# A change to a kernel

A Trainium2 kernel in Tile. Each change is traced through the code before it is run; then its result is given, and at the end why.

## The inputs

From the reference program:

~~~python
kernel_name = 'mk_adaln_d1_jaxref_r4_69b49a'
~~~

The reference program's inputs, by name, type and shape:

~~~text
L0_attn_out: float32 [4, 2048, 256]
L0_attn_Ww: float32 [256, 256]
L0_attn_Wr: float32 [256, 256]
L0_attn_decay: float32 [4]
L0_attn_log_alpha: float32 [4]
L0_ffn_w1_w: float32 [1024, 256]
L0_ffn_w1_s: float32 [1024]
L0_ffn_w2_w: float32 [1024, 256]
L0_ffn_w2_s: float32 [1024]
L0_ffn_h1_w: float32 [1024, 1024]
L0_ffn_h1_s: float32 [1024]
L0_ffn_h2_w: float32 [1024, 1024]
L0_ffn_h2_s: float32 [1024]
L0_ffn_w3_w: float32 [256, 1024]
L0_ffn_w3_s: float32 [256]
L0_c: float32 [4, 256]
L0_wmod: float32 [256, 1536]
~~~

## The kernel

This version passes the check below.

~~~python
from contextlib import ExitStack, contextmanager
import numpy as np
import concourse.bass as bass
import concourse.tile as tile
from concourse import mybir
from concourse._compat import with_exitstack
F32 = mybir.dt.float32
FR = mybir.dt.float32r
BF = mybir.dt.bfloat16
U16 = mybir.dt.uint16
I32 = mybir.dt.int32
AF = mybir.ActivationFunctionType
ALU = mybir.AluOpType
AX = mybir.AxisListType
PSUM = bass.MemoryType.PSUM
DRAM = bass.MemoryType.DRAM
P = 128
C = 64
K = 32
IDENT = 0
KEPT = 128
DIFF, STRICT, PROW, TAIL = (KEPT + n for n in (0, 64, 128, 192))
NCONST = KEPT + 193
def constants():
    i = np.arange(P)
    t = (i % C)[:, None]
    col = np.arange(C)[None, :]
    out = np.zeros((P, NCONST), np.float32)
    out[:, IDENT:IDENT + P] = np.eye(P)
    out[:, DIFF:DIFF + C] = np.maximum(col - t, 0)
    out[:, STRICT:STRICT + C] = col > t
    out[:, PROW:PROW + C] = np.arange(C)
    out[:, TAIL] = C - 1 - i % C
    return out
def over(ap, dim, n):
    shape = list(ap.shape)
    shape.insert(dim, n)
    return ap.unsqueeze(dim).to_broadcast(shape)
class Engine:
    def __init__(self, eng):
        self.eng, self.last = eng, None
    def __getattr__(self, name):
        make = getattr(self.eng, name)
        def call(*args, **kwargs):
            made = make(*args, **kwargs)
            self.last = made.ins
            return made
        return call
@with_exitstack
def adaln_block_kernel(ctx: ExitStack, tc: tile.TileContext, x_in, ww, wr, decay, log_alpha, w1, w2, h1, h2, w3, scol,
                       s3, c_t, wmod, consts, out):
    nc = tc.nc
    B, T, D = x_in.shape
    H = decay.shape[0]
    HID = w1.shape[1]
    NK, NH = D // P, HID // P
    NS = T // C
    NP = NS // 2
    N = 2 * B * C
    EPS = 1e-5
    pe, dve, act, pool, sp = (Engine(e) for e in (nc.tensor, nc.vector, nc.scalar, nc.gpsimd, nc.sync))
    engines = (pe, dve, act, pool, sp)
    @contextmanager
    def stage():
        with ExitStack() as stack:
            for e in engines:
                if e.last is not None:
                    stack.enter_context(tc.issue_after(e.last))
            yield
    cp = ctx.enter_context(tc.tile_pool(name="const", bufs=1))
    ps2 = ctx.enter_context(tc.tile_pool(name="ps2", bufs=2, space=PSUM))
    ps1 = ctx.enter_context(tc.tile_pool(name="ps1", bufs=1, space=PSUM))
    pf = ctx.enter_context(tc.tile_pool(name="pf", bufs=3, space=PSUM))
    dp = ctx.enter_context(tc.tile_pool(name="dram", bufs=1, space=DRAM))
    kept = cp.tile([P, KEPT], F32, name="kept")
    ident = kept[:, IDENT:IDENT + P]
    wwT = cp.tile([P, NK, D], F32, name="wwT")
    wrT = cp.tile([P, 2, NK, D], F32, name="wrT")
    sc = cp.tile([P, 4, NH], F32, name="sc")
    LT = cp.tile([P, 4, C], F32, name="LT")
    NLT = cp.tile([P, 4, C], F32, name="NLT")
    gpT = cp.tile([P, 2, C], F32, name="gpT")
    gtail = cp.tile([P, H], F32, name="gtail")
    gC = cp.tile([P, 2], F32, name="gC")
    mod = cp.tile([P, 4, 2, D], F32, name="mod")
    modT = cp.tile([P, 4, B], F32, name="modT")
    half = cp.tile([P, 8], F32, name="half")
    SA, CA, GA, GB = range(4)
    fw1 = cp.tile([P, NK, HID], FR, name="fw1")
    fw2 = cp.tile([P, NK, HID], FR, name="fw2")
    fw3 = cp.tile([P, NH, D], FR, name="fw3")
    flag = cp.tile([1, 1], I32, name="flag")
    ys = [cp.tile([P, 2, D], F32, name=f"y{n}") for n in range(6)]
    rks = [cp.tile([P, 2, D], F32, name=f"rk{n}") for n in range(2)]
    keys = [cp.tile([P, 2, 2, 2, C + 1], F32, name=f"keys{n}") for n in range(2)]
    vs = [cp.tile([P, 2, D], F32, name=f"v{n}") for n in range(2)]
    rkgs = [cp.tile([P, 2, 2, 2, C], F32, name=f"rkg{n}") for n in range(2)]
    xn0 = rkgs[0].rearrange("q p n b t -> q (p n b t)").rearrange("q (n d) -> q n d", n=2)
    wkgs = [cp.tile([P, 2, D], F32, name=f"wkg{n}") for n in range(2)]
    hid = cp.tile([P, 2, D], F32, name="hid")
    IT = cp.tile([P, 2, 8, C], F32, name="IT")
    E = cp.tile([P, 2, 8, C], F32, name="E")
    S = cp.tile([P, 2, 4, C], F32, name="S")
    U = cp.tile([P, K, K], F32, name="U")
    Z = cp.tile([P, 16, K], F32, name="Z")
    Dm = cp.tile([P, 2, 8, K], F32, name="Dm")
    d1 = dp.tile([4, 2, 8, K, K], F32, name="d1")
    d2 = dp.tile([K, 4, 2, 8, K], F32, name="d2")
    fhs = [dp.tile([NH, P, NH, P], F32, name=f"fh{n}") for n in range(2)]
    dve.memset(half, -0.5)
    pool.memset(keys[0], 0.0)
    pool.memset(S, 0.0)
    pool.memset(wkgs[0], 0.0)
    ap = ctx.enter_context(tc.tile_pool(name="att", bufs=1))
    st = ctx.enter_context(tc.tile_pool(name="stats", bufs=2))
    def move(out, in_):
        sp.dma_start(out=out, in_=in_)
    def heads(t):
        return t.rearrange("q n (a d) -> q (n a) d", d=C)
    def load(s):
        for b in range(2):
            move(out=ys[s % 6][C * b:C * b + C], in_=x_in[b::2, s * C:(s + 1) * C, :].rearrange("q t d -> t q d"))
    def moments(x):
        mv = st.tile([P, 2, 2], F32, tag="mv", name="mv")
        for n in range(2):
            bs = st.tile([P, 6], F32, tag="bs", name="bs")
            dve.bn_stats(bs, x[:, n, :])
            dve.bn_aggr(mv[:, n, :], bs)
        rs = st.tile([P, 2], F32, tag="rs", name="rs")
        dve.tensor_scalar(rs, mv[:, :, 1], EPS, None, ALU.add)
        pool.tensor_tensor(rs, rs, half[:, 0:2], ALU.pow)
        return mv, rs
    def local_hidden(s, hid):
        x = ys[s % 6]
        mv, rs = moments(x)
        for n in range(2):
            dve.scalar_tensor_tensor(hid[:, n, :], x[:, n, :], mv[:, n, 0:1], mod[:, CA, n, :], ALU.subtract, ALU.mult)
        for n in range(2):
            dve.scalar_tensor_tensor(hid[:, n, :], hid[:, n, :], rs[:, n:n + 1], mod[:, SA, n, :], ALU.mult, ALU.add)
        sq = ap.tile([P, 2, D], F32, tag="sq", name="sq")
        act.activation(sq, hid, AF.Square)
        return sq
    def local_sizes(sq):
        rn = st.tile([P, 8], F32, tag="rn", name="rn")
        dve.tensor_reduce(rn, heads(sq), AX.X, ALU.add)
        dve.tensor_scalar(rn, rn, 1e-24, None, ALU.max)
        pool.tensor_tensor(rn, rn, half, ALU.pow)
        return rn
    def local_units(s, hid, rn):
        pool.tensor_tensor(heads(rks[s % 2]), heads(hid), over(rn, 2, C), ALU.mult)
    def local_residual(s, hid):
        x = ys[s % 6]
        t = ap.tile([P, 2, D], F32, tag="tmp", name="gh")
        pool.tensor_tensor(t, hid, mod[:, GA], ALU.mult)
        pool.tensor_tensor(x, x, t, ALU.add)
    def local_keys(s, hid):
        key, rk = keys[s % 2], rks[s % 2]
        tp = ps2.tile([P, 2, 2, 2, P], F32, tag="a2", name="tp")
        for a, src in enumerate((hid, rk)):
            for p in range(2):
                for n in range(2):
                    pe.transpose(tp[:, a, p, n, :], src[:, n, p * P:(p + 1) * P], ident)
        hT = ap.tile([P, 2, 2, P], F32, tag="hT", name="hT")
        act.copy(hT[:, :, 0, :], tp[:, 0, :, 0, :])
        act.copy(hT[:, :, 1, :].rearrange("q p (b t) -> q p b t", t=C)[:, :, ::-1, :],
                 tp[:, 0, :, 1, :].rearrange("q p (b t) -> q p b t", t=C))
        k4, old = (t.rearrange("q p n b t -> q (p n b) t") for t in (key, keys[1 - s % 2]))
        if s > 0:
            dve.tensor_copy(k4[:, :, 0:1], old[:, :, C:C + 1])
        act.copy(k4[:, :, 1:C + 1], tp[:, 1].rearrange("q p n (b t) -> q (p n b) t", t=C))
        return hT
    def local_reads(s):
        pool.tensor_tensor(rkgs[s % 2].rearrange("q p n b t -> q p (n b) t"),
                           keys[s % 2].rearrange("q p n b t -> q p (n b) t")[:, :, :, 1:C + 1], over(gpT, 2, 4), ALU.mult)
    def local_shift(s):
        rk, wkg = rks[s % 2], wkgs[s % 2]
        for b in range(2):
            if s > 0:
                move(out=wkg[C * b:C * b + 1], in_=rks[1 - s % 2][C * b + C - 1:C * b + C])
            move(out=wkg[C * b + 1:C * b + C], in_=rk[C * b:C * b + C - 1])
    def local_writes(s):
        w4 = wkgs[s % 2].rearrange("q n (a d) -> q n a d", d=C)
        pool.tensor_tensor(w4, w4, over(over(gtail, 1, 2), 3, C), ALU.mult)
    def local_values(s, hT):
        vp = ps1.tile([P, 2, D], F32, tag="a1", name="vp")
        for n in range(2):
            for k in range(NK):
                pe.matmul(vp[:, n, :], lhsT=hT[:, k, n, :], rhs=wwT[:, k, :], start=k == 0, stop=k == NK - 1)
        act.copy(vs[s % 2], vp)
    def local_grams():
        Gs = []
        for i in range(2):
            G = ps2.tile([P, 2, 2, 256], F32, tag="a2", name="G")
            Gs.append(G)
            for p in range(2):
                for n in range(2):
                    for h in range(2):
                        r = slice(C * h, C * h + C)
                        for b in range(2):
                            pe.matmul(G[C * b:C * b + C, h, p, n * (C + 1):(n + 1) * (C + 1)],
                                      lhsT=keys[i][r, p, n, b, 0:C], rhs=keys[i][r, p, n, b, :], start=True, stop=True)
        def masked(to, i, at, by):
            g4 = Gs[i].rearrange("q h p m -> q (h p) m")[:, :, 0:2 * (C + 1)].rearrange("q a (n t) -> q a n t", t=C + 1)
            dve.tensor_tensor(to[:, i].rearrange("q (a n) t -> q a n t", n=2), g4[:, :, :, at:at + C], over(by, 2, 2),
                              ALU.mult)
        for i in range(2):
            masked(E, i, 0, NLT)
        for b in range(2):
            for k in range(2):
                r = slice(C * b + K * k, C * b + K * k + K)
                move(out=d1[2 * b + k].rearrange("s u j i -> j (s u) i"),
                     in_=E.rearrange("q s u i -> q (s u) i")[r, :, K * k:K * k + K])
        for g in range(2):
            move(out=U[C * g:C * g + C], in_=d1.rearrange("x s u j i -> (x s u) j i"))
        for i in range(2):
            masked(IT, i, 1, LT)
        pool.memset(Z, 0.0)
        diag = Z.rearrange("q c i -> q (c i)")
        for g in range(2):
            pool.memset(diag[C * g:C * g + C, g::K + 2], 1.0)
    def local_inverse(j):
        n, w = j // 2 + 1, K - 1 - j
        t = ap.tile([P, 16, K], F32, tag="zt", name="zt")
        dve.tensor_tensor(t[:, 0:n, 0:w], Z[:, 0:n, j:j + 1].to_broadcast([P, n, w]), over(U[:, j, j + 1:K], 1, n),
                          ALU.mult)
        dve.tensor_tensor(Z[:, 0:n, j + 1:K], Z[:, 0:n, j + 1:K], t[:, 0:n, 0:w], ALU.add)
    def local_blocks():
        dst = d2.rearrange("(c g) x s u i -> g (x s u) c i", g=2)
        for g in range(2):
            move(out=dst[g], in_=Z[C * g:C * g + C])
        E4 = E.rearrange("q s (a n) i -> q (s a) n i", n=2)
        for b in range(2):
            for k in range(2):
                for n in range(2):
                    r = slice(C * (b ^ n) + K * k, C * (b ^ n) + K * k + K)
                    move(out=E4[r, :, n, K * k:K * k + K],
                         in_=d2[:, 2 * b + k].rearrange("j s (a n) i -> j (s a) n i", n=2)[:, :, n, :])
    def local_diagonal():
        E4, D4 = (t.rearrange("q s (a n) i -> q (s a) n i", n=2) for t in (E, Dm))
        dve.transpose(D4[:, :, 0, :], E4[:, :, 0, 0:K])
        for b in range(2):
            dve.transpose(D4[C * b:C * b + K, :, 1, :], E4[C * (1 - b):C * (1 - b) + K, :, 1, 0:K])
    def local_merge1():
        yp = ps2.tile([P, 2, 512], F32, tag="a2", name="yp")
        for i in range(2):
            for u in range(8):
                for b in range(2):
                    a, e, n, m = C * b, C * (b ^ u % 2), u % 2, (4 * i + u // 2) * K
                    pe.matmul(yp[e + K:e + C, n, m:m + K], lhsT=E[a:a + K, i, u, K:C], rhs=Dm[a:a + K, i, u, :],
                              start=True, stop=True)
        Y = ap.tile([P, 2, 8, K], F32, tag="Y", name="Y")
        for b in range(2):
            r = slice(C * b + K, C * b + C)
            act.copy(Y.rearrange("q s (a n) i -> q n (s a) i", n=2)[r],
                     yp[r, :, 0:8 * K].rearrange("q n (a i) -> q n a i", i=K))
        return Y
    def local_merge2(Y):
        ep = ps1.tile([P, 2, 8, K], F32, tag="a1", name="ep")
        for i in range(2):
            for u in range(8):
                for b in range(2):
                    a = C * b
                    pe.matmul(ep[a:a + K, i, u, :], lhsT=Y[a + K:a + C, i, u, :], rhs=E[a + K:a + C, i, u, K:C],
                              start=True, stop=True)
        for b in range(2):
            r = slice(C * b, C * b + K)
            act.copy(E[r, :, :, K:C], ep[r])
    UNITS = [(p, n, h, b) for p in range(2) for n in range(2) for h in range(2) for b in range(2)]
    BY_NH = [(p, n, h, b) for p in range(2) for b in range(2) for n in range(2) for h in range(2)]
    BY_NB = [(p, n, h, b) for p in range(2) for h in range(2) for n in range(2) for b in (1, 0)]
    def at(p, h):
        return slice(P * p + C * h, P * p + C * h + C)
    def rec_state(s):
        key, rkg, v = keys[s % 2], rkgs[s % 2], vs[s % 2]
        R = ps2.tile([P, 2, 512], F32, tag="a2", name="R")
        O = ps2.tile([P, 2, 512], F32, tag="a2", name="O")
        for p, n, h, b in UNITS:
            r, m = slice(C * h, C * h + C), (2 * n + p) * C
            e = C * (b ^ n)
            pe.matmul(R[e:e + C, h, m:m + C], lhsT=key[r, p, n, b, 0:C], rhs=S[r, b, 2 * p + n, :], start=True, stop=True)
        for p, n, h, b in BY_NH:
            r, o, m = slice(C * h, C * h + C), C * (h ^ n), (2 * p + b) * C
            pe.matmul(O[o:o + C, n, m:m + C], lhsT=S[r, b, 2 * p + n, :], rhs=rkg[r, p, n, b, :], start=True, stop=True)
        by = "q n (p h e) -> q h (n p) e"
        dve.tensor_tensor(v.rearrange(by, p=2, h=2), v.rearrange(by, p=2, h=2),
                          R[:, :, 0:256].rearrange("q h (m e) -> q h m e", e=C), ALU.subtract)
        oT = ap.tile([P, 4, 2, C], F32, tag="oT", name="oT")
        act.copy(oT.rearrange("q (p n) b t -> q n p (b t)", n=2), O[:, :, 0:256].rearrange("q n (p c) -> q n p c", p=2))
        return oT
    def rec_values(s):
        v = vs[s % 2]
        V = ps2.tile([P, 2, 512], F32, tag="a2", name="V")
        for p, n, h, b in BY_NB:
            q, e, u = slice(C * b, C * b + C), C * (b ^ n), 4 * h + 2 * p + n
            pe.matmul(V[q, n, at(p, h)], lhsT=E[e:e + C, s % 2, u, :], rhs=v[e:e + C, n, at(p, h)], start=True, stop=True)
        vn = ap.tile([P, 2, D], F32, tag="vn", name="vn")
        act.copy(vn, V[:, :, 0:D])
        return vn
    def rec_update(s, vn, oT):
        wkg = wkgs[s % 2]
        new = ps2.tile([P, 2, 2, 256], F32, tag="a2", name="new")
        OI, SS = new[:, :, 0, :], new[:, :, 1, :]
        for p, n, h, b in UNITS:
            q, m = slice(C * b, C * b + C), (2 * p + n) * C
            pe.matmul(SS[C * h:C * h + C, b, m:m + C], lhsT=wkg[q, n, at(p, h)], rhs=vn[q, n, at(p, h)],
                      start=True, stop=True)
        for p, n, h, b in UNITS:
            q, o, u, m = slice(C * b, C * b + C), C * (h ^ n), 4 * h + 2 * p + n, (2 * p + n) * C
            pe.matmul(OI[o:o + C, b, m:m + C], lhsT=vn[q, n, at(p, h)], rhs=IT[q, s % 2, u, :], start=True, stop=True)
        for p in range(2):
            m = slice(2 * p, 2 * p + 2)
            dve.scalar_tensor_tensor(S[:, :, m, :].rearrange("q b m e -> q b (m e)"),
                                     S[:, :, m, :].rearrange("q b m e -> q b (m e)"), gC[:, p:p + 1],
                                     SS[:, :, p * P:(p + 1) * P], ALU.mult, ALU.add)
        new4 = OI.rearrange("q b (m t) -> q m b t", t=C)
        if oT is None:
            oT = ap.tile([P, 4, 2, C], F32, tag="oT", name="oT")
            dve.tensor_copy(oT, new4)
        else:
            dve.tensor_tensor(oT, new4, oT, ALU.add)
        return oT
    def rec_out(s, oT):
        y = ys[s % 6]
        ap_ = ps1.tile([P, 2, D], F32, tag="a1", name="ap_")
        for n in range(2):
            for p in range(2):
                pe.matmul(ap_[:, n, :], lhsT=oT[:, 2 * p + n].rearrange("q b t -> q (b t)"), rhs=wrT[:, n, p, :],
                          start=p == 0, stop=p == 1)
        t = ap.tile([P, 2, D], F32, tag="tmp", name="ga")
        dve.tensor_tensor(t, ap_, mod[:, GA], ALU.mult)
        pool.tensor_tensor(y, y, t, ALU.add)
    def split(to, a, eng=None):
        act.copy(to[0], a)
        (eng or dve).tensor_tensor(to[1], a, to[0].bitcast(F32), ALU.subtract)
    def ffn_norm(s, xn=None):
        y = ys[s % 6]
        mv, rs = moments(y)
        xn = ap.tile([P, 2, D], F32, tag="xn", name="xn") if xn is None else xn
        for n in range(2):
            dve.tensor_scalar(xn[:, n, :], y[:, n, :], mv[:, n, 0:1], rs[:, n:n + 1], ALU.subtract, ALU.mult)
        return xn
    def ffn_turn(s, xn, hs, exact):
        tp = ps1.tile([P, NK, 2, P], F32, tag="a1", name="tpf")
        for k in range(NK):
            for n in range(2):
                pe.transpose(tp[:, k, n, :], xn[:, n, k * P:(k + 1) * P], ident)
        half_ = slice(s % 2 * B * C, (s % 2 + 1) * B * C)
        hm = ap.tile([P, NK, B * C], F32, tag="hm", name="hm") if exact else hs[:, :, 0, half_]
        for k in range(NK):
            for b in range(B):
                act.activation(hm[:, k, C * b:C * b + C], tp[:, k, b // 2, C * (b % 2):C * (b % 2) + C],
                               AF.Identity, bias=modT[:, k, b:b + 1], scale=modT[:, 2 + k, b:b + 1])
        if exact:
            split([hs[:, :, 0, half_], hs[:, :, 1, half_]], hm)
    class Ffn:
        GATED, GELU, LAST = 16, 64, 8
        UNITS = GATED + GELU + LAST
        def __init__(self, g, i, hs, fp, exact):
            self.steps, self.fp, self.exact = range(2 * g, 2 * g + 2) if i is None else (2 * g + i,), fp, exact
            self.n = len(self.steps) * B * C
            self.a = hs if i is None else hs[:, :, :, i * B * C:(i + 1) * B * C]
            self.parts = 2 if exact else 1
            self.next, self.new = None, []
        def run(self):
            for o in range(NH):
                yield from self.gated(o)
            for layer in range(2):
                for o in range(NH):
                    yield from self.hidden(layer, o)
            for i in range(len(self.steps)):
                for n in range(2):
                    yield from self.last(i, n)
        def ring(self, k):
            return self.fp.tile([P, k, P], FR if self.exact else F32, tag="w", name="w", bufs=3)
        def fetch(self, src, o):
            t = self.ring(src.shape[0] // P)
            move(out=t, in_=src[:, o:o + P].rearrange("(k p) o -> p k o", p=P))
            return t
        def acts(self, o):
            if o == 0:
                self.next = self.fp.tile([P, NH, self.parts, self.n], FR if self.exact else F32, tag="act", name="act")
            to = self.next[:, o, 0, :]
            if self.exact:
                to = self.fp.tile([P, self.n], F32, tag="raw", name="raw", bufs=3)
            return to
        def done(self, o, to, eng=None):
            if self.exact:
                split([self.next[:, o, 0, :], self.next[:, o, 1, :]], to, eng)
            if o == NH - 1:
                self.a = self.next
        def product(self, ps, w, units):
            count = w.shape[1] * self.parts
            for m in range(count):
                k, i = divmod(m, self.parts)
                pe.matmul(ps, lhsT=w[:, k, :], rhs=self.a[:, k, i, :], start=m == 0, stop=m == count - 1)
                if (m + 1) * units % count == 0 and m < count - 1:
                    yield
        def gated(self, o):
            pair = []
            for w, src in ((fw1, w1), (fw2, w2)):
                ps = pf.tile([P, self.n], F32, tag="f", name="ps1")
                w = w[:, :, o * P:o * P + P] if self.exact else self.fetch(src, o * P)
                yield from self.product(ps, w, 1)
                pair.append(ps)
                if len(pair) == 1:
                    sg = self.fp.tile([P, self.n], F32, tag="sg", name="sg", bufs=2)
                    act.activation(sg, ps, AF.Silu, scale=sc[:, 0, o:o + 1])
                    yield
            to = self.acts(o)
            dve.scalar_tensor_tensor(to, pair[1], sc[:, 1, o:o + 1], sg, ALU.mult, ALU.mult)
            self.done(o, to, pool if o < NH - 2 else dve)
            yield
        def hidden(self, layer, o):
            ps = pf.tile([P, self.n], F32, tag="f", name="ps2")
            if self.exact:
                w = self.ring(NH)
                move(out=w.bitcast(F32), in_=fhs[layer][o])
            else:
                w = self.fetch((h1, h2)[layer], o * P)
            yield from self.product(ps, w, 4)
            to = self.acts(o)
            act.activation(to, ps, AF.Gelu, scale=sc[:, 2 + layer, o:o + 1])
            self.done(o, to)
            yield
        def last(self, i, n):
            if n == 0:
                self.ps = pf.tile([P, 2, D], F32, tag="f", name="ps3")
            at_ = slice((2 * i + n) * P, (2 * i + n + 1) * P)
            for d in (0,) if self.exact else range(0, D, P):
                w = fw3 if self.exact else self.fetch(w3, d)
                count = NH * self.parts
                for m in range(count):
                    k, j = divmod(m, self.parts)
                    pe.matmul(self.ps[:, n, d:d + w.shape[2]], lhsT=self.a[:, k, j, at_], rhs=w[:, k, :],
                              start=m == 0, stop=m == count - 1)
                    if d == 0 and m == count // 2 - 1:
                        yield
            end = self.steps[i] == NS - 1
            if n == 1 or end:
                m = slice(n, n + 1) if end else slice(0, 2)
                t = ap.tile([P, 2, D], F32, tag="gb", name="gb")
                dve.tensor_tensor(t[:, m], self.ps[:, m], mod[:, GB, m], ALU.mult)
                self.new.append((self.steps[i], t, m))
                if end or self.steps[i] == NS - 2:
                    self.store(dve)
            yield
        def store(self, eng):
            s, t, m = self.new.pop(0)
            y = ys[s % 6]
            eng.tensor_tensor(y[:, m], y[:, m], t[:, m], ALU.add)
            for b in range(2):
                rows = out[b::2, s * C:(s + 1) * C, :].rearrange("q t d -> t q d")
                move(out=rows[:, m], in_=y[C * b:C * b + C, m])
    with tc.tile_pool(name="setup", bufs=1) as su:
        cT = su.tile([P, NK, B], F32, name="cT")
        move(out=cT, in_=c_t.rearrange("(k p) b -> p k b", p=P))
        wmv = wmod.rearrange("(k p) o -> p k o", p=P)
        wm = [su.tile([P, NK, 2 * D], F32, name=f"wm{n}") for n in range(3)]
        move(out=wm[0], in_=wmv[:, :, 0:2 * D])
        load(0)
        dec = su.tile([P, 2, H], F32, name="dec")
        move(out=dec[:, 0, :], in_=decay.partition_broadcast(P))
        sk = su.tile([P, NCONST - KEPT], F32, name="sk")
        move(out=sk, in_=consts[:, KEPT:NCONST])
        load(1)
        move(out=kept, in_=consts[:, 0:KEPT])
        for j in (1, 2):
            move(out=wm[j], in_=wmv[:, :, 2 * j * D:2 * (j + 1) * D])
        move(out=wwT, in_=ww.rearrange("(k p) o -> p k o", p=P))
        parts = [(t, w, k) for t, w in ((fw1, w1), (fw2, w2)) for k in range(NK)]
        parts += [(fw3, w3, k) for k in range(0, NH, 4)] + [(fhs[n], w, k) for n, w in enumerate((h1, h2)) for k in range(NH)]
        staged = []
        def fetch(eng):
            t = su.tile([P, HID], F32, tag="st", name="st", bufs=16)
            _, w, k = parts[len(staged)]
            staged.append(t)
            k2 = HID // w.shape[1]
            eng.dma_start(out=t.rearrange("q (k o) -> q k o", k=k2),
                          in_=w[P * k:P * (k + k2), :].rearrange("(k p) o -> p k o", p=P))
        bad = pf.tile([1, 512], F32, tag="f", name="bad")
        ones = su.tile([P, 1], BF, name="ones")
        dve.memset(ones, 1.0)
        def inspect(n):
            to, w, k = parts[n]
            low = su.tile([P, HID], BF, tag="low", name="low", bufs=2)
            nc.scalar.copy(low, staged[n].bitcast(U16).rearrange("q (o e) -> q o e", e=2)[:, :, 0])
            for m in range(2):
                nc.tensor.matmul(bad, lhsT=ones, rhs=low[:, 512 * m:512 * m + 512], start=n == 0 and m == 0,
                          stop=n == len(parts) - 1 and m == 1)
            if w is not h1 and w is not h2:
                k2 = HID // w.shape[1]
                nc.vector.tensor_copy(to[:, k:k + k2, :].rearrange("q k o -> q (k o)"), staged[n])
        def layer(n):
            to, w, k = parts[n]
            move(out=to[:, :, k, :].rearrange("o p c -> p o c"), in_=staged[n].rearrange("q (o c) -> q o c", c=P))
        scT = su.tile([P, NK, B], F32, name="scT")
        act.activation(scT, cT, AF.Silu)
        with stage():
            for m in range(6):
                fetch(act)
        with stage():
            gam = su.tile([P, H], F32, name="gam")
            act.activation(gam, dec[:, 0, :], AF.Sigmoid)
            lg = su.tile([P, H], F32, name="lg")
            act.activation(lg, gam, AF.Ln)
        move(out=dec[:, 1, :], in_=log_alpha.partition_broadcast(P))
        move(out=wrT[:, 0], in_=wr.rearrange("(k p) o -> p k o", p=P))
        for h in range(2):
            move(out=wrT[C * (1 - h):C * (1 - h) + C, 1], in_=wr.rearrange("(k h p) o -> h p k o", h=2, p=C)[h])
        s3b = su.tile([P, D], F32, name="s3b")
        move(out=s3b, in_=s3.partition_broadcast(P))
        move(out=sc, in_=scol)
        def part(at_, n):
            return sk[:, at_ - KEPT:at_ - KEPT + n]
        scb = su.tile([P, NK, B, C], F32, name="scb")
        dve.tensor_copy(scb, over(scT, 3, C))
        def rows(n, k):
            return scb[:, k, 2 * n:2 * n + 2, :].rearrange("q b t -> q (b t)")
        for n in range(2):
            ps = pf.tile([P, 2, D], F32, tag="f", name="ps_mod")
            for k in range(NK):
                pe.matmul(ps, lhsT=rows(n, k), rhs=wm[0][:, k, :], start=k == 0, stop=k == NK - 1)
            dve.tensor_copy(mod[:, SA, n, :], ps[:, 0, :])
            dve.tensor_scalar(mod[:, CA, n, :], ps[:, 1, :], 1.0, None, ALU.add)
        lgc = su.tile([P, 2], F32, name="lgc")
        for h in range(2):
            r = slice(C * h, C * h + C)
            dve.tensor_copy(lgc[r, :], lg[r, :].rearrange("q (p h) -> q h p", h=2)[:, h, :])
        with stage():
            for p in range(2):
                for h in range(2):
                    head = 2 * p + h
                    act.activation(LT[:, 2 * h + p, :], part(DIFF, C), AF.Exp, scale=lg[:, head:head + 1])
            act.activation(gtail, lg, AF.Exp, scale=part(TAIL, 1))
            for p in range(2):
                act.activation(gpT[:, p, :], part(PROW, C), AF.Exp, scale=lgc[:, p:p + 1])
            act.activation(gC, lgc, AF.Exp, scale=float(C))
        h0, h1_ = hid, su.tile([P, 2, D], F32, name="hid1")
        rn = local_sizes(local_hidden(0, h0))
        local_units(0, h0, rn)
        with stage():
            dve.tensor_tensor(LT, LT, over(part(STRICT, C), 1, 4), ALU.mult)
            dve.tensor_scalar(NLT, LT, -1.0, None, ALU.mult)
            rn = local_sizes(local_hidden(1, h1_))
            local_units(1, h1_, rn)
            for m in range(4):
                fetch(act)
        with stage():
            hT = local_keys(0, h0)
            local_values(0, hT)
            local_shift(0)
        with stage():
            hT = local_keys(1, h1_)
            local_grams()
        with stage():
            local_values(1, hT)
            local_reads(1)
            local_shift(1)
            local_writes(0)
            local_writes(1)
            load(2)
            load(3)
            for m in range(6):
                fetch(act)
        for n in range(len(parts)):
            inspect(n)
            if len(staged) < len(parts):
                fetch(nc.scalar)
        with stage():
            for n in range(6, len(parts)):
                layer(n)
        alc = su.tile([P, 2, 2], F32, name="alc")
        with stage():
            for h in range(2):
                r = slice(C * h, C * h + C)
                for n in range(2):
                    dve.tensor_copy(alc[r, n, :], dec[r, 1, :].rearrange("q (p h) -> q h p", h=2)[:, h ^ n, :])
            act.activation(alc, alc, AF.Exp)
            for j, to in ((2, GA), (5, GB)):
                for n in range(2):
                    ps = pf.tile([P, 2, D], F32, tag="f", name="ps_mod")
                    for k in range(NK):
                        pe.matmul(ps[:, 0, :], lhsT=rows(n, k), rhs=wm[j // 2][:, k, j % 2 * D:j % 2 * D + D],
                                  start=k == 0, stop=k == NK - 1)
                    raw = su.tile([P, D], F32, tag="raw", name="raw", bufs=4)
                    act.copy(raw, ps[:, 0, :])
                    ab = su.tile([P, D], F32, tag="size", name="size", bufs=2)
                    dve.scalar_tensor_tensor(ab, raw, -1.0, raw, ALU.mult, ALU.max)
                    dve.tensor_scalar(ab, ab, 0.25, None, ALU.max)
                    dve.tensor_scalar(raw, raw, 0.0, 2.0, ALU.is_ge, ALU.mult)
                    dve.scalar_tensor_tensor(mod[:, to, n, :], raw, -1.0, ab, ALU.add, ALU.mult)
            psT = ps1.tile([P, 512], F32, tag="a1", name="ps_modT")
            for n in range(4):
                for k in range(NK):
                    at_ = 3 * D + n * P
                    pe.matmul(psT[:, n * B:n * B + B], lhsT=wm[at_ // (2 * D)][:, k, at_ % (2 * D):at_ % (2 * D) + P],
                              rhs=scT[:, k, :], start=k == 0, stop=k == NK - 1)
        with stage():
            for j in range(K - 1):
                local_inverse(j)
            local_residual(0, h0)
            local_residual(1, h1_)
        with stage():
            local_blocks()
        with stage():
            rn = local_sizes(local_hidden(2, hid))
            local_units(2, hid, rn)
            dve.tensor_tensor(mod[:, GB], mod[:, GB], over(s3b, 1, 2), ALU.mult)
            dve.tensor_copy(modT[:, 0:2, :], psT[:, 0:2 * B])
            dve.tensor_scalar(modT[:, 2:4, :], psT[:, 2 * B:4 * B], 1.0, None, ALU.add)
            for p in range(2):
                for n in range(2):
                    dve.tensor_scalar(wrT[:, n, p, :], wrT[:, n, p, :], alc[:, n, p:p + 1], None, ALU.mult)
            local_residual(2, hid)
        with stage():
            local_diagonal()
            Y = local_merge1()
        with stage():
            local_merge2(Y)
        with stage():
            vn = rec_values(0)
        with stage():
            oT = rec_update(0, vn, None)
        with stage():
            rec_out(0, oT)
            ffn_norm(0, xn0)
        some = su.tile([1, 1], F32, name="some")
        dve.tensor_reduce(some, bad, AX.X, ALU.add)
        dve.tensor_scalar(flag, some, 0.0, None, ALU.is_gt)
    val = nc.values_load(flag, min_val=0, max_val=1)
    NU = Ffn.UNITS
    FIRST = 2 * NU - Ffn.LAST
    def planned(exact, hs, fp):
        plan, had = {}, {"hs": hs}
        def add(u, what, *args, to=None):
            def do():
                got = what(*(had[a[1:]] if isinstance(a, str) else a for a in args))
                if to:
                    had[to] = got
            plan.setdefault(u, []).append(do)
        def turned(s):
            if s % 2 == 0:
                had["hs"] = new_hs(fp, exact)
            ffn_turn(s, had["xn"], had["hs"], exact)
        def later(u, n):
            for _ in range(n):
                u += 2 if u < FIRST else 1
            return u
        def recur(s, u):
            add(u, rec_values, s, to="vn")
            add(later(u, 3), rec_update, s, "=vn", "=oT", to="oT")
            add(later(u, 6), rec_out, s, "=oT")
            add(later(u, 10), ffn_norm, s, to="xn")
            add(later(u, 13), turned, s)
        def local(s, u, new=True):
            if new:
                add(u, local_hidden, s, hid, to="sq")
                add(later(u, 3), local_sizes, "=sq", to="rn")
                add(later(u, 4), local_units, s, hid, "=rn")
                add(later(u, 9), local_residual, s, hid)
            add(later(u, 7), local_shift, s)
            add(later(u, 8), local_keys, s, hid, to="hT")
            add(later(u, 11), local_values, s, "=hT")
            add(later(u, 11), local_reads, s)
            add(later(u, 12), local_writes, s)
        add(0, rec_state, 1, to="oT")
        recur(1, 8)
        local(2, -12, False)
        u = 4
        for g in range(1, NP):
            a, b = 2 * g, 2 * g + 1
            if g > 1:
                u = later(merge, 6)
                add(max(u - 18, 0), load, a)
                add(max(u + 2, 0), load, b)
                local(a, u)
                u = later(u, 11)
            local(b, u)
            add(later(u, 12), local_grams)
            u = later(u, 21)
            for j in range(K - 1):
                add(later(u, j // 2 if g == 1 else j * 2 // 3), local_inverse, j)
            u = later(u, K // 2 if g == 1 else (K - 2) * 2 // 3 + 1)
            add(u, local_blocks)
            merge = max(later(u, 11), FIRST + NU * (g - 2) + 10)
            m = merge
            add(m - 4, rec_state, a, to="oT")
            add(m - 1, local_diagonal)
            add(m, local_merge1, to="Y")
            add(later(m, 3), local_merge2, "=Y")
            recur(a, later(m, 6))
            add(later(m, 12), rec_state, b, to="oT")
            recur(b, later(m, 16))
        return plan, had
    def new_hs(fp, exact):
        return fp.tile([P, NK, 2 if exact else 1, N], FR if exact else F32, tag="hs", name="hs", bufs=1)
    def steps(exact):
        for e in engines:
            e.last = None
        with tc.tile_pool(name="ffn", bufs=2) as fp:
            hs = new_hs(fp, exact)
            with stage():
                ffn_turn(0, xn0, hs, exact)
            plan, had = planned(exact, hs, fp)
            u, f = 0, None
            for g, i in [(0, 0), (0, 1)] + [(g, None) for g in range(1, NP)]:
                before, f = f, Ffn(g, i, had["hs"], fp, exact)
                for n, _ in enumerate(f.run()):
                    if before and n == 17:
                        with stage():
                            before.store(pool)
                    if i is None and g < NP - 1 and n == NU - 2:
                        with stage():
                            f.store(pool)
                    for what in plan.pop(u, ()):
                        with stage():
                            what()
                    u += 1
            assert not plan, plan
    with tc.If(val == 0) as cmp:
        steps(True)
    with cmp.Else():
        steps(False)
def kernel(**inputs):
    import concourse.bacc as _bacc
    from concourse.bass_utils import run_bass_kernel_spmd as _run
    g = {k: np.asarray(v) for k, v in inputs.items()}
    scales = np.stack([g[f"L0_ffn_{k}_s"].reshape(-1, P) for k in ("w1", "w2", "h1", "h2")])
    given = {
        "x": g["L0_attn_out"], "ww": g["L0_attn_Ww"].T, "wr": g["L0_attn_Wr"].T, "decay": g["L0_attn_decay"],
        "log_alpha": g["L0_attn_log_alpha"], "w1": g["L0_ffn_w1_w"].T, "w2": g["L0_ffn_w2_w"].T,
        "h1": g["L0_ffn_h1_w"].T, "h2": g["L0_ffn_h2_w"].T, "w3": g["L0_ffn_w3_w"].T,
        "scol": scales.transpose(2, 0, 1), "s3": g["L0_ffn_w3_s"], "c_t": g["L0_c"].T, "wmod": g["L0_wmod"],
        "consts": constants(),
    }
    nc = _bacc.Bacc("TRN2", target_bir_lowering=False, num_devices=1)
    arrays, args = {}, []
    for name, a in given.items():
        a = np.ascontiguousarray(a)
        arrays[f"in_{name}_dram"] = a
        args.append(nc.dram_tensor(f"in_{name}_dram", a.shape, mybir.dt.from_np(a.dtype), kind="ExternalInput").ap())
    shape = g["L0_attn_out"].shape
    args.append(nc.dram_tensor("out_0_dram", shape, F32, kind="ExternalOutput").ap())
    with tile.TileContext(nc, schedule_with_timeline_sim=True) as tc:
        adaln_block_kernel(tc, *args)
    r = _run(nc, [arrays], core_ids=[0])
    return r.results[0]["out_0_dram"]
~~~

## The check

Each version is built for the chip and then run in the instruction-level simulator with its race detector on. The run must end, and the outputs must be finite and agree with the reference within bounds. A version can fail by a data race, a semaphore race, a deadlock, NaN or inf, wrong values, a read of memory that it has not written, or a refusal by the build. The simulator fills memory that was never written with NaN and refuses most reads of bytes that still belong to an earlier tile. Tile gives a tile its slot at its first write; tiles of one tag take their slots in the order in which the code first writes them, while other ready work may be reordered; a deadlock over slots is found when the kernel is built. The race detector takes semaphore waits and drains, with what follows from them, as order. Queue order serves between TensorE's matmuls and transposes, except in the row-tile case below; on another engine it does not order a compute instruction's write after an earlier compute instruction's read, whatever the distance. It also counts as data races, when nothing orders them, two engines on one PSUM bank and 32-partition quadrant, reads included; two matmuls from different row tiles of one tiling mode into one bank and quadrant; and two Pool instructions in which different Q7 cores both read or both write the same 16 partitions, the cores being counted from each operand's start partition. A wait on an engine's compute instruction covers its earlier compute instructions. Most reads of SBUF or PSUM bytes last written under another tensor's name are refused, padding included.

## Change 1, to the kernel above

~~~diff
--- before.py
+++ after.py
@@ -374,7 +374,7 @@
             return self.fp.tile([P, k, P], FR if self.exact else F32, tag="w", name="w", bufs=3)
         def fetch(self, src, o):
             t = self.ring(src.shape[0] // P)
-            move(out=t, in_=src[:, o:o + P].rearrange("(k p) o -> p k o", p=P))
+            nc.sync.dma_start(out=t, in_=src[:, o:o + P].rearrange("(k p) o -> p k o", p=P))
             return t
         def acts(self, o):
             if o == 0:
@@ -414,7 +414,7 @@
             ps = pf.tile([P, self.n], F32, tag="f", name="ps2")
             if self.exact:
                 w = self.ring(NH)
-                move(out=w.bitcast(F32), in_=fhs[layer][o])
+                nc.sync.dma_start(out=w.bitcast(F32), in_=fhs[layer][o])
             else:
                 w = self.fetch((h1, h2)[layer], o * P)
             yield from self.product(ps, w, 4)
@@ -507,6 +507,8 @@
         move(out=wrT[:, 0], in_=wr.rearrange("(k p) o -> p k o", p=P))
         for h in range(2):
             move(out=wrT[C * (1 - h):C * (1 - h) + C, 1], in_=wr.rearrange("(k h p) o -> h p k o", h=2, p=C)[h])
+        load(2)
+        load(3)
         s3b = su.tile([P, D], F32, name="s3b")
         move(out=s3b, in_=s3.partition_broadcast(P))
         move(out=sc, in_=scol)
@@ -535,7 +537,7 @@
             for p in range(2):
                 act.activation(gpT[:, p, :], part(PROW, C), AF.Exp, scale=lgc[:, p:p + 1])
             act.activation(gC, lgc, AF.Exp, scale=float(C))
-        h0, h1_ = hid, su.tile([P, 2, D], F32, name="hid1")
+        h0, h1_ = (su.tile([P, 2, D], F32, name=f"hid{n}") for n in range(2))
         rn = local_sizes(local_hidden(0, h0))
         local_units(0, h0, rn)
         with stage():
@@ -558,8 +560,6 @@
             local_shift(1)
             local_writes(0)
             local_writes(1)
-            load(2)
-            load(3)
             for m in range(6):
                 fetch(act)
         for n in range(len(parts)):
@@ -582,7 +582,7 @@
                     for k in range(NK):
                         pe.matmul(ps[:, 0, :], lhsT=rows(n, k), rhs=wm[j // 2][:, k, j % 2 * D:j % 2 * D + D],
                                   start=k == 0, stop=k == NK - 1)
-                    raw = su.tile([P, D], F32, tag="raw", name="raw", bufs=4)
+                    raw = su.tile([P, D], F32, tag="raw", name="raw", bufs=2)
                     act.copy(raw, ps[:, 0, :])
                     ab = su.tile([P, D], F32, tag="size", name="size", bufs=2)
                     dve.scalar_tensor_tensor(ab, raw, -1.0, raw, ALU.mult, ALU.max)
@@ -596,22 +596,25 @@
                     pe.matmul(psT[:, n * B:n * B + B], lhsT=wm[at_ // (2 * D)][:, k, at_ % (2 * D):at_ % (2 * D) + P],
                               rhs=scT[:, k, :], start=k == 0, stop=k == NK - 1)
         with stage():
+            rn = local_sizes(local_hidden(2, hid))
+            local_units(2, hid, rn)
+            local_residual(0, h0)
+            local_residual(1, h1_)
+            hT = local_keys(2, hid)
+            local_residual(2, hid)
+        with stage():
             for j in range(K - 1):
                 local_inverse(j)
-            local_residual(0, h0)
-            local_residual(1, h1_)
         with stage():
             local_blocks()
         with stage():
-            rn = local_sizes(local_hidden(2, hid))
-            local_units(2, hid, rn)
+            rn = local_sizes(local_hidden(3, hid))
             dve.tensor_tensor(mod[:, GB], mod[:, GB], over(s3b, 1, 2), ALU.mult)
             dve.tensor_copy(modT[:, 0:2, :], psT[:, 0:2 * B])
             dve.tensor_scalar(modT[:, 2:4, :], psT[:, 2 * B:4 * B], 1.0, None, ALU.add)
             for p in range(2):
                 for n in range(2):
                     dve.tensor_scalar(wrT[:, n, p, :], wrT[:, n, p, :], alc[:, n, p:p + 1], None, ALU.mult)
-            local_residual(2, hid)
         with stage():
             local_diagonal()
             Y = local_merge1()
@@ -646,51 +649,60 @@
             for _ in range(n):
                 u += 2 if u < FIRST else 1
             return u
-        def recur(s, u):
+        def recur(s, u, link):
             add(u, rec_values, s, to="vn")
-            add(later(u, 3), rec_update, s, "=vn", "=oT", to="oT")
-            add(later(u, 6), rec_out, s, "=oT")
-            add(later(u, 10), ffn_norm, s, to="xn")
-            add(later(u, 13), turned, s)
-        def local(s, u, new=True):
-            if new:
-                add(u, local_hidden, s, hid, to="sq")
-                add(later(u, 3), local_sizes, "=sq", to="rn")
-                add(later(u, 4), local_units, s, hid, "=rn")
-                add(later(u, 9), local_residual, s, hid)
+            add(later(u, link), rec_update, s, "=vn", "=oT", to="oT")
+            add(later(u, 2 * link), rec_out, s, "=oT")
+            add(later(u, 2 * link + 3), ffn_norm, s, to="xn")
+            add(later(u, 3 * link + 4), turned, s)
+        def local(s, u):
+            add(u, local_hidden, s, hid, to="sq")
+            add(later(u, 3), local_sizes, "=sq", to="rn")
+            add(later(u, 4), local_units, s, hid, "=rn")
+            add(later(u, 9), local_residual, s, hid)
             add(later(u, 7), local_shift, s)
             add(later(u, 8), local_keys, s, hid, to="hT")
             add(later(u, 11), local_values, s, "=hT")
             add(later(u, 11), local_reads, s)
             add(later(u, 12), local_writes, s)
         add(0, rec_state, 1, to="oT")
-        recur(1, 8)
-        local(2, -12, False)
-        u = 4
+        add(1, local_shift, 2)
+        add(2, local_values, 2, hT)
+        add(3, local_units, 3, hid, rn)
+        add(6, local_writes, 2)
+        add(6, local_reads, 2)
+        recur(1, 8, 3)
+        add(10, local_keys, 3, hid, to="hT")
+        add(11, local_residual, 3, hid)
+        add(14, local_values, 3, "=hT")
+        add(16, local_shift, 3)
+        add(16, local_reads, 3)
+        add(20, local_writes, 3)
+        u = 18
         for g in range(1, NP):
             a, b = 2 * g, 2 * g + 1
             if g > 1:
-                u = later(merge, 6)
-                add(max(u - 18, 0), load, a)
-                add(max(u + 2, 0), load, b)
+                u = later(merge, 10)
+                add(u - 20, load, a)
+                add(u, load, b)
                 local(a, u)
-                u = later(u, 11)
-            local(b, u)
-            add(later(u, 12), local_grams)
-            u = later(u, 21)
+                local(b, later(u, 13))
+                u = later(u, 26)
+            add(u, local_grams)
+            u = later(u, 10)
             for j in range(K - 1):
                 add(later(u, j // 2 if g == 1 else j * 2 // 3), local_inverse, j)
             u = later(u, K // 2 if g == 1 else (K - 2) * 2 // 3 + 1)
             add(u, local_blocks)
             merge = max(later(u, 11), FIRST + NU * (g - 2) + 10)
-            m = merge
+            m, link = merge, 3 if g == 1 else 4
             add(m - 4, rec_state, a, to="oT")
             add(m - 1, local_diagonal)
             add(m, local_merge1, to="Y")
-            add(later(m, 3), local_merge2, "=Y")
-            recur(a, later(m, 6))
-            add(later(m, 12), rec_state, b, to="oT")
-            recur(b, later(m, 16))
+            add(later(m, link), local_merge2, "=Y")
+            recur(a, later(m, 2 * link), link)
+            add(later(m, 4 * link - 1), rec_state, b, to="oT")
+            recur(b, later(m, 5 * link), link)
         return plan, had
     def new_hs(fp, exact):
         return fp.tile([P, NK, 2 if exact else 1, N], FR if exact else F32, tag="hs", name="hs", bufs=1)
@@ -705,7 +717,11 @@
             u, f = 0, None
             for g, i in [(0, 0), (0, 1)] + [(g, None) for g in range(1, NP)]:
                 before, f = f, Ffn(g, i, had["hs"], fp, exact)
-                for n, _ in enumerate(f.run()):
+                run, n = f.run(), 0
+                while True:
+                    with stage():
+                        if next(run, run) is run:
+                            break
                     if before and n == 17:
                         with stage():
                             before.store(pool)
@@ -715,7 +731,7 @@
                     for what in plan.pop(u, ()):
                         with stage():
                             what()
-                    u += 1
+                    u, n = u + 1, n + 1
             assert not plan, plan
     with tc.If(val == 0) as cmp:
         steps(True)
~~~

### Trace

1. Hunks in order.
 - Weight fetches call `nc.sync.dma_start` directly, so `sp.last` no longer records them (tag `w`, 3 slots).
 - `load(2)` and `load(3)` move earlier (`ys[2]`, `ys[3]`).
 - `h0` becomes a new `su` tile, `hid0`.
 - `raw` goes from 4 to 2 slots.
 - `local_hidden(2)`, sizes, units, residuals and `local_keys(2, hid)` move ahead of the inverse; `local_hidden(3, hid)` and its sizes enter the setup.
 - The plan is rewritten: `hT` and `rn` from the setup are passed in as objects, and a `link` spacing is added.
 - Each FFN step runs inside `stage()`.

2. Fetches. `issue_after` adds an edge from each traced instruction on an engine to that engine's recorded one, and the fetch is now also traced under a stage. Every edge points to an instruction written earlier. The ring still has 3 slots, and the matmuls that read an old `w` are written before the fetch that needs its slot. No forward edge comes from this hunk.

3. Loads. `ys[2]` and `ys[3]` are kept tiles with no earlier contents. Both `load` calls come before `local_hidden(2, hid)` and `local_hidden(3, hid)`, under the same names. This closes.

4. Space. D = 256, since four heads of 64 are used. `hid0` takes 2·256·4 = 2048 bytes per partition. `raw` loses two slots of 256·4 = 1024, also 2048 bytes. The sum does not change. With two slots, each `raw` ends in its `mod[:, to, n, :]` write before the third is first written, so program order frees the slot.

5. Moved setup work. Does `local_units(2)` overwrite `rks[0]` too soon? Its readers are the transposes of `local_keys(0)` and the moves of `local_shift(0)` and `local_shift(1)`, all written earlier, so Tile orders the write after them. `local_keys(2)` writes `keys[0]`, last read by `local_grams`, and reads column C of `keys[1]`, filled by `local_keys(1)`. Its PSUM tile is tag `a2`; `psT`, still live, is tag `a1`, so the single `a1` slot is not requested. `hid` is overwritten for step 3 in a stage after `local_residual(2, hid)`. These accesses hold.

6. Plan values for the first group.
 - `rec_state(1)` at 0 reads `keys[1]`, `rkgs[1]` and `vs[1]`.
 - `local_shift(2)` at 1 reads `rks[1]` before `local_units(3)` at 3 overwrites it.
 - `local_reads(2)` at 6 writes `rkgs[0]`, the storage of `xn0`, after `ffn_turn(0, xn0, …)`.
 - `rec_values(1)` is at 8, `rec_update(1)` at 14, `rec_out(1)` at 20.
 - `local_values(3)` at 14 follows the read of `vs[1]` at 8; `local_shift(3)` at 16 follows the read of `wkgs[1]` at 14.
 - Grams at 18 follow `local_keys(3)` at 10 and both reads of the old E and IT.
 - Inverses start at 38, blocks are at 70, merge is max(92, 168 − 88 + 10) = 92.
 - `rec_state(2)` is at 88, the turn of 2 at 98 + 26 = 124, the turn of 3 at 122 + 26 = 148.
 
 Group 1 begins at 168, so both turns precede it. The second single-step FFN occupies 84 to 167 and its gated part ends at 99, so `new_hs` at 124 follows the last read of the old `hs`. The numeric schedule is consistent.

7. FFN stages. `next(run, run) is run` ends the loop when the generator is exhausted, and `n` counts from zero as `enumerate` did. A unit is entered and left inside one `stage()`, so no context crosses a yield. Values and counts are unchanged.

8. Tiles carried into the branches. Which tiles made in the setup are read inside the `If` and `Else`? `kept`, `fw1`, `modT`, `hid` and `xn0` belong to the const pool, are each one storage, and are never requested again. The step-0 normalised input is deliberately put in `rkgs[0]` through `ffn_norm(0, xn0)`, not in tag `xn`.
 The new lines differ. `hT = local_keys(2, hid)` makes `ap.tile(..., tag="hT")` in a pool with `bufs=1`, and `add(2, local_values, 2, hT)` reads that object. `steps` runs twice, once under `tc.If(val == 0)` and once under `cmp.Else()`, so this one tile has readers in both arms.

9. Slot of tag `hT` by hand. In the setup, the tiles of keys 0 and keys 1 are freed after their values, and keys 2 takes the only slot. In the `If` arm at unit 2, `local_values(2, hT)` reads it. At unit 10 of the same arm, `add(10, local_keys, 3, hid, to="hT")` first writes a new `hT` and needs the slot. A tile's release depends on all of its accessors, and the accessors of the step-2 `hT` include the matmuls traced at unit 2 of the `Else` arm.
 Those come after the `If` arm, and an arm is scheduled as a discrete unit whose instructions do not mix with those outside. So the first write at unit 10 waits for a release that waits for a read in the later arm, which cannot be scheduled until the first arm is finished. That is a cycle at build time, independent of `val`.

10. `rn`. `add(3, local_units, 3, hid, rn)` holds a setup tile of tag `rn` in the same way. That tag has two slots, so later sizes may pass through the other slot. It does not need to fail for step 9 to hold.

11. Weighing. The arithmetic, aliases and space close. The slot cycle on `hT` is certain on any schedule if releases cover both arms, and the build finds it first. If the builder instead released at the new request, the `Else` read would be of a dead tile, a lesser possibility. The forecast is a deadlock over the single `hT` slot.

Verdict before the run: it deadlocks (chance of passing: 23 in 100).

### Result

The version deadlocked.

~~~text
DeadlockException: Deadlock detected!
Tile hT_1065 (needed by I-1066, InstTensorCopy from kernel.py::45) is waiting for a slot of tag 'hT' (without tag= or offset=, a tile's tag is its name) of pool 'att' (bufs=1); all of that tag's slots are held by hT_572.
If the tiles on a line above must be live at the same time, raise bufs= for their tag or give some of them another tag.
  line 760, in kernel: with tile.TileContext(nc, schedule_with_timeline_sim=True) as tc:
~~~

## Trying a fix

Step 9 found this: `hT_572` is the setup tile of `local_keys(2, hid)`, holding the one slot of tag `hT`, and `hT_1065` is the next request, from step 3's keys. This repair uses storage outside the rotating tags; `ys[5]` is idle until step 5. Step 10's `rn` gets `ys[4]`.

~~~diff
--- before.py
+++ after.py
@@ -141,6 +141,6 @@
         act.activation(sq, hid, AF.Square)
         return sq
-    def local_sizes(sq):
-        rn = st.tile([P, 8], F32, tag="rn", name="rn")
+    def local_sizes(sq, rn=None):
+        rn = st.tile([P, 8], F32, tag="rn", name="rn") if rn is None else rn
         dve.tensor_reduce(rn, heads(sq), AX.X, ALU.add)
         dve.tensor_scalar(rn, rn, 1e-24, None, ALU.max)
@@ -154,5 +154,5 @@
         pool.tensor_tensor(t, hid, mod[:, GA], ALU.mult)
         pool.tensor_tensor(x, x, t, ALU.add)
-    def local_keys(s, hid):
+    def local_keys(s, hid, hT=None):
         key, rk = keys[s % 2], rks[s % 2]
         tp = ps2.tile([P, 2, 2, 2, P], F32, tag="a2", name="tp")
@@ -161,5 +161,5 @@
                 for n in range(2):
                     pe.transpose(tp[:, a, p, n, :], src[:, n, p * P:(p + 1) * P], ident)
-        hT = ap.tile([P, 2, 2, P], F32, tag="hT", name="hT")
+        hT = ap.tile([P, 2, 2, P], F32, tag="hT", name="hT") if hT is None else hT
         act.copy(hT[:, :, 0, :], tp[:, 0, :, 0, :])
         act.copy(hT[:, :, 1, :].rearrange("q p (b t) -> q p b t", t=C)[:, :, ::-1, :],
@@ -601,5 +601,5 @@
             local_residual(0, h0)
             local_residual(1, h1_)
-            hT = local_keys(2, hid)
+            hT = local_keys(2, hid, ys[5].rearrange("q k (n c) -> q k n c", n=2))
             local_residual(2, hid)
         with stage():
@@ -609,5 +609,5 @@
             local_blocks()
         with stage():
-            rn = local_sizes(local_hidden(3, hid))
+            rn = local_sizes(local_hidden(3, hid), ys[4][:, 0, 0:8])
             dve.tensor_tensor(mod[:, GB], mod[:, GB], over(s3b, 1, 2), ALU.mult)
             dve.tensor_copy(modT[:, 0:2, :], psT[:, 0:2 * B])
~~~

Both carried values now lie in const tiles that are never requested again, so neither arm waits for the other. The reads at units 2 and 3 come before `load(4)` at unit 92 and `load(5)` at 112. Shapes match: 2·256 equals 2·2·128 elements, and no space is added. The remaining risk is a second fault in the rewritten plan, such as another slot cycle or a race, that the deadlock hid. Chance of passing: 82 in 100.

The patched version passed the check.

The pass confirms that readers in both arms no longer block the build once `hT` sits in `ys[5]`. Moving `rn` to `ys[4]` was not tested alone, so its need is unproven, and the patched version was not run on a chip. It cures the fault and keeps every part of the change. It gives up a little freedom: `load(4)` and `load(5)` must now also follow those readers. That the two names in the message are the tiles of steps 2 and 3 is likely, not printed.

## Why change 1 failed

A pool tile's slot is released only after all of its accessors, and an `If` or `Else` arm is scheduled as a discrete unit. A tile read in both arms therefore keeps its slot through the first. That is documented Tile behaviour; `bufs=1` comes from the code and the message. Before the change, `local(2, -12, False)` made `hT` inside each arm, at unit 4, and passed it through `had`, so no `hT` tile had readers in both.

On a chip. The build stops while the instructions are being ordered, so no program exists and nothing reaches a chip.

The trace in hindsight. The forecast was right. Step 9 decided it, with step 8 supplying the two arms. One number in step 6 is false: "`rec_state(2)` is at 88, the turn of 2 at 98 + 26 = 124". `recur(a, later(m, 2 * link), link)` with m = 92 and link 3 starts at 104, so the turn falls at 104 + 26 = 130. It still lies after the gated units 84 to 99 and before 168, so that closure stands.

The result settles the doubt of step 11: the release did not happen at the new request. Step 10 left `rn` open; the message does not mention that tag, and the patched version takes the carried `rn` out of it too, so the two-slot case was not run.

To carry over. When work is moved ahead of an `If`/`Else` pair, check each pool tile made before it and used in the second arm, whether or not the first arm uses it too. If such tiles hold all the slots of their tag and the first arm requests that tag again, the request waits for a release that waits for the second arm, and the build deadlocks.
